# A change to a kernel

A Trainium2 kernel in raw Bass. Each change is traced through the code before it is run; then its result is given, and at the end why.

## The inputs

From the reference program:

~~~python
kernel_name = 'mk_flamingo_gated_d1_seqx_r8_35eb1a'
~~~

The reference program's inputs, by name, type and shape:

~~~text
x: float32 [32, 128, 128]
ctx_1024: float32 [32, 128, 128]
g_xattn: float32 [1]
g_ffn: float32 [1]
L0_ffn_in_proj_w: float32 [384, 128]
L0_ffn_in_proj_b: float32 [384]
L0_ffn_out_proj_w: float32 [128, 128]
L0_ffn_out_proj_b: float32 [128]
L0_ffn_gate_w: float32 [8, 128]
L0_ffn_gate_b: float32 [8]
L0_ffn_expert_w: float32 [8, 128, 128]
L0_ffn_expert_b: float32 [8, 128]
L0_ffn_ln1_w: float32 [128]
L0_ffn_ln1_b: float32 [128]
L0_ffn_ln2_w: float32 [128]
L0_ffn_ln2_b: float32 [128]
~~~

## The kernel

This version passes the check below. Parts that the changes do not touch are left out, as marked.

~~~python
from contextlib import ExitStack
import numpy as np
import concourse.bass as bass
from concourse import mybir
ALU = mybir.AluOpType
ACT = mybir.ActivationFunctionType
AX_X = mybir.AxisListType.X
F32 = mybir.dt.float32
BF16 = mybir.dt.bfloat16
P = 128
B = 32
H = 16
D = P // H
HS = H // 2
NE = 8
HALF = NE // 2
G = 2
W = G * P
GROUPS = B // G
TILES = G * 4
HEADS = 4
RING = 4
PARTS = 3
SLOTS = 7
Q_PART = (0, 1, 0, 1, 0, 1, 2)
K_PART = (0, 1, 2, 0, 1, 2, 0)
STACK = SLOTS + 1
LAG = 13
AV_LAG = LAG + 2
U_COPY = AV_LAG + 4
U_TURN = U_COPY + 1
U_NORM = U_COPY + 2
U_ADD = U_COPY + 3
UNITS = 2 * GROUPS
# ... lines 35 to 41 stand in the diff
SCALE = float(D) ** -0.5
EPS = 1e-5
MASKED = -1e30
def gated_block_kernel(nc, x, ctx_in, g_x, g_f, wq_t, wk_t, wv_t, wo_t, bq, bk, bv, bo,
# ... lines 46 to 48 left out
    with es:
# ... lines 50 to 53 left out
        idf = sb("idf", [P, P])
        idb = sb("idb", [P, P], BF16)
        mqk = sb("mqk", [P, P], BF16)
        mkq = sb("mkq", [P, P], BF16)
# ... lines 58 to 61 left out
        gwt = sb("gwt", [P, NE]); gbb = sb("gbb", [P, NE])
# ... lines 63 to 68 left out
        x_all = sb("x_all", [P, B, P]); c_all = sb("c_all", [P, B, P])
        xn2_all = sb("xn2_all", [P, B, P]); att_all = c_all
        qk = [sb(f"qk{i}", [P, HS, 2, W], BF16) for i in range(RING)]
# ... lines 72 to 84 left out
        mts = [sb(f"mts{i}", [P, P], BF16) for i in range(2)]
        pt = [sb(f"pt{i}", [P, HEADS, P]) for i in range(4)]
        us = [sb(f"us{i}", [P, W]) for i in range(2)]
# ... lines 88 to 90 left out
        s_bank = [ps(f"s_bank{i}", [P, 512]) for i in range(2)]
        st_bank = [ps(f"st_bank{i}", [P, 512]) for i in range(2)]
        u_bank = [ps(f"u_bank{i}", [P, 512]) for i in range(2)]
        t_bank = ps("t_bank", [P, 512])
        m_bank = ps("m_bank", [P, 512])
        m_bank_b = m_bank[:, :].bitcast(BF16)
# ... lines 97 to 109 left out
        mrow = [sem(f"max_rows_written{b}") for b in range(2)]
        st = sem("scores_t"); ex = sem("exponentials"); av_s = sem("av")
        ucopy = sem("u_copied"); ut = sem("u_transposed"); rec_s = sem("reciprocal"); norm = sem("normalised")
# ... lines 113 to 119 left out
        def seq_at(n, delay):
            q, r = divmod(n - delay, 4)
            return q if r == 0 and is_seq(q) else None
# ... lines 123 to 129 left out
        def high_parts(u):
            return u + 1 if u < GROUPS else 2 * (u + 1) - GROUPS
# ... lines 132 to 148 left out
        def later_constants(sp, first, end):
# ... lines 150 to 154 left out
            for i in range(first, end):
                if i < 11:
                    dst, src = whole[i]
                    sp.dma_start(dst[:, :], src).then_inc(c_late, 16)
                elif i < 18:
                    dst, src = rows[i - 11]
                    row(sp, dst[:, :], src, c_late)
                elif i < 20:
                    dst, src = columns[i - 18]
# ... lines 164 to 166 left out
                elif i < LATER - 1:
                    half, k = divmod(i - 20, 2)
                    dst, src = ((bqs, bq), (bks, bk))[k]
                    sp.dma_start(dst[64 * half:64 * half + 64, :],
                                 src.rearrange("(d hs half o) -> half d hs o", hs=HS, half=2, o=1)[half],
                                 allow_slow_non_contiguous=True).then_inc(c_late, 16)
        def stack_parts(queue, u, last_part):
            i = u % RING
            for slot in range(SLOTS):
                rq, rk = Q_PART[slot], K_PART[slot]
# ... lines 177 to 182 stand in the diff
                if 0 <= u < UNITS:
                    if u >= RING:
                        sp.wait_ge(st, (u - RING + 1) * TILES)
                    sp.dma_start(qk[u % RING][SLOTS:P:8, :, 0, :], qrow[in_y(u)][:, :]).then_inc(stk[u % RING], 16)
                    sp.wait_ge(h0_s, high_parts(u))
                    stack_parts(sp, u, 0)
                    if u >= 1:
                        sp.wait_ge(h1_s, u + 1)
                        stack_parts(sp, u, 1)
                    sp.wait_ge(h2_s, u + 1)
                    stack_parts(sp, u, 2)
                if AHEAD <= s + 7 < GROUPS:
                    load_inputs(sp, s + 7)
                if 0 <= s <= 8:
# ... lines 197 to 203 stand in the diff
                    pool.wait_ge(ln, rows_done(u - 2))
                by = 1.0 / SCALE ** 2 if in_x(u) else 1.0
                pool.tensor_scalar(ve[u % 2][:, :], mv[u % 2][:, :, 1], by, EPS * by,
                                   ALU.mult, ALU.add).then_inc(rstd_s, 1)
# ... lines 208 to 251 left out
            def max_split(q):
# ... lines 253 to 257 left out
                if q >= 2:
                    pool.wait_ge(mt, q - 1)
                pool.tensor_scalar(to[:, :, 0, :], whole, 1.0, 0.0, ALU.mult, ALU.add).then_inc(ms, 1)
# ... lines 261 to 263 left out
                pool.tensor_scalar(to[:, :, 1, :], rest, 1.0, 0.0, ALU.mult, ALU.add).then_inc(ms, 1)
                pool.wait_ge(ms, 4 * q + 3)
                pool.tensor_tensor(to[:, :, 2, :], rest, to[:, :, 1, :], ALU.subtract).then_inc(ms, 1)
# ... lines 267 to 273 stand in the diff
                q = seq_at(n, 4)
                if q is not None:
                    max_split(q)
                q = seq_at(n, U_ADD)
                if q is not None and q < B:
# ... lines 279 to 297 left out
                if in_x(s + 3):
                    if t == 5:
# ... lines 300 to 306 stand in the diff
                    pe.wait_ge(perm, u + 1)
                    srcs = [xp[u % 2][:, 0, :], xp[u % 2][:, 1, :], cp[u % 2][:, 0, :], cp[u % 2][:, 1, :]]
                else:
                    pe.wait_ge(rope, (u - GROUPS + 1) * 4)
                    srcs = [xr[:, 0, :], xr[:, 1, :], one(xn2_all, u * G), one(xn2_all, u * G + 1)]
                if u > GROUPS:
                    pe.wait_ge(vy, u - GROUPS)
                elif u >= 1:
                    pe.wait_ge(r_s, high_parts(u - 1))
                for i, a in enumerate(srcs):
                    ins = pe.transpose(t_bank[:, i * P:(i + 1) * P], a, idf[:, :])
                ins.then_inc(tr, 1)
            def project(u):
                pe.wait_ge(txr_s, u - GROUPS + 1)
                pe.matmul(t_bank[:, 0:W], wqp[:, :], txr[:, 0:W], start=True, stop=True)
                pe.matmul(t_bank[:, W:2 * W], wkp[:, :], txr[:, 0:W], start=True, stop=True).then_inc(proj, 1)
            def project_v(u):
                pe.wait_ge(r_s, high_parts(u))
                for b in range(G):
                    ins = pe.matmul(t_bank[:, b * P:(b + 1) * P], txr[:, (G + b) * P:(G + b + 1) * P], wv[:, :],
                                    start=True, stop=True)
                ins.then_inc(vproj, 1)
            def triangle(bank, mask, block, half):
                rows = slice(64 * half, 64 * half + 64)
                outs = slice(64 * block, 64 * block + 64)
                to = bank[outs, :].rearrange("p (j k) -> p j k", j=HEADS)[:, :, outs]
                pe.matmul(to, idb[rows, rows], mask[rows, rows].unsqueeze(1).broadcast_to([64, HEADS, 64]),
                          start=True, stop=False, skip_group_check=True)
            def product(bank, n, j, keys_first, quarters):
                u, t = divmod(n, TILES)
                b, r, half = t // 4, (t % 4) // 2, t % 2
                rows = slice(64 * half, 64 * half + 64)
                q = qk[u % RING][rows, HEADS * r + j, 0, b * P:(b + 1) * P]
                k = qk[u % RING][rows, HEADS * r + j, 1, b * P:(b + 1) * P]
                fixed, moving = (k, q) if keys_first else (q, k)
                to = bank[:, j * P:(j + 1) * P]
                masked = in_y(u)
                for outs in (slice(0, 64), slice(64, P)) if quarters else (slice(0, P),):
                    ins = pe.matmul(to[outs, :], fixed[:, outs], moving,
                                    start=not masked, stop=True, skip_group_check=masked)
                return ins
            def scores(n, m):
# ... lines 349 to 363 left out
                for i in range(2):
                    if mask_n:
                        triangle(s_bank[n % 2], mqk, i, n % 2)
                    if mask_m:
                        triangle(st_bank[m % 2], mkq, i, m % 2)
                for j in range(HEADS):
                    if n is not None:
                        ins = product(s_bank[n % 2], n, j, False, quarters)
                        if j == HEADS - 1:
                            ins.then_inc(sc, 1)
                    if m is not None:
# ... lines 375 to 380 stand in the diff
                pe.wait_ge(ex, m + 1)
                if t == 0:
                    if in_y(u):
                        pe.wait_ge(vy, u - GROUPS + 1)
                    else:
                        pe.wait_ge(vx, u + 1)
                if t % 4 == 0 and m >= TILES:
                    pe.wait_ge(norm, m // 4 - 1)
                for j in range(HEADS):
                    h = 2 * (HEADS * r + j) + half
                    v = vaug[u % RING][:, b, h, 16 * (1 - half):16 * (1 - half) + 32]
                    ins = pe.matmul(u_bank[b][32 * j:32 * j + 32, r * P:(r + 1) * P], v, pt[m % 4][:, j, :],
                                    start=half == 0, stop=half == 1, skip_group_check=True)
                ins.then_inc(av_s, 1)
            def transpose_max(q):
# ... lines 396 to 401 stand in the diff
                for r in range(2):
# ... lines 403 to 409 stand in the diff
                    pe.wait_ge(c_idb, 16)
# ... lines 411 to 413 left out
                q = seq_at(n, 6)
                if q is not None:
                    transpose_max(q)
                tile_n = n if 0 <= n < LAST_TILE else None
                tile_m = n - LAG if 0 <= n - LAG < LAST_TILE else None
                if tile_n is not None or tile_m is not None:
# ... lines 420 to 426 stand in the diff
                    transpose_inputs(s + 2)
                if in_y(s + 2):
                    if t == 0:
                        transpose_inputs(s + 2)
                    if t == 2:
# ... lines 432 to 438 stand in the diff
                else:
                    act.wait_ge(proj, u - GROUPS + 1)
                if u >= 2:
                    act.wait_ge(stk[(u - 2) % RING], stacked(u - 2))
                if in_x(u):
                    act.activation(part[u % 2][:, 0:2 * PARTS:PARTS, :],
                                   t_bank[:, :].rearrange("c (o t) -> c o t", o=2), ACT.Copy).then_inc(h0_s, 1)
# ... lines 446 to 454 left out
            def values(u):
                act.wait_ge(x_in[u % AHEAD], 32 * (u // AHEAD + 1))
                if u >= RING:
                    act.wait_ge(av_s, (u - RING + 1) * TILES)
                else:
                    act.wait_ge(c_val[u], 1)
                act.activation(vaug[u % RING][:, :, :, 16:16 + D],
                               pair(c_all, u).rearrange("k b (h d) -> k b h d", d=D), ACT.Copy).then_inc(vx, 1)
            def exp(m):
# ... lines 464 to 470 stand in the diff
                if q >= 2:
# ... lines 472 to 485 stand in the diff
                    for dst, src, by in ((wqp, wq, SCALE), (wkp, wk, 1.0)):
                        act.activation(dst[:, :].rearrange("i (half d hs) -> i half d hs", half=2, hs=HS),
                                       src[:, :].rearrange("i (d hs half) -> i half d hs", half=2, hs=HS),
                                       ACT.Copy, scale=by).then_inc(c_w, 1)
                    act.activation(bqsc[:, :], bqs[:, :], ACT.Copy, scale=SCALE).then_inc(c_w, 1)
                    act.wait_ge(c_w, 3)
                q = seq_at(n, 6)
                if q is not None:
# ... lines 494 to 500 stand in the diff
                    values(s)
# ... lines 502 to 506 left out
                if in_y(s + 2):
                    if t == 1:
# ... lines 509 to 515 stand in the diff
                else:
                    dve.wait_ge(res, (u - GROUPS + 1) * G)
                if u >= 2:
                    dve.wait_ge(ln, rows_done(u - 2))
                if in_y(u - 2):
                    dve.wait_ge(ln2, u - 2 - GROUPS + 1)
                for b in range(G):
                    dve.bn_stats(stats[u % 2][:, b, :], one(x_all, u * G + b)).then_inc(stat, 1)
# ... lines 524 to 559 left out
            def maxima(n):
                q, t = divmod(n, 4)
                r, half = t // 2, t % 2
# ... lines 563 to 565 left out
                first = HS * half + HEADS * r
# ... lines 567 to 569 left out
            def normalise(q):
                b = q % 2
                view = u_bank[b][:, W:2 * W].rearrange("q (h w) -> q h w", w=16)
                dve.wait_ge(ut, q + 1)
                dve.reciprocal(rec[b][:, :], view[:, :, D]).then_inc(rec_s, 1)
                dve.wait_ge(rec_s, q + 1)
                rb = rec[b][:, :].unsqueeze(2).broadcast_to([P, H, D])
                if q >= B:
                    dve.tensor_tensor(one(att_all, q).rearrange("q (h d) -> q h d", d=D),
                                      view[:, :, 0:D], rb, ALU.mult).then_inc(norm, 1)
                else:
                    if q >= 2:
                        dve.wait_ge(res, q - 1)
# ... lines 583 to 589 stand in the diff
                if s == LATE_STEP + 2 and t == 0:
                    dve.wait_ge(c_late, 16 * LATER)
# ... lines 592 to 598 stand in the diff
                    if t == 0:
                        normalised(s + 2)
# ... lines 601 to 604 left out
                if n == FIRST_SLOT + 5:
# ... lines 606 to 614 left out
                if in_y(s + 2):
                    if t == 4:
# ... lines 617 to 622 stand in the diff
            pool.tensor_tensor(r_out, v_eps, mhalf[:, :], ALU.pow).then_inc(semaphore, 1)
        def two(name, shape):
            return [sb(f"{name}{i}", shape) for i in range(2)]
        zo_t = two("z_att_t", [P, W])
        zh = two("z_h", [P, G, P])
# ... lines 628 to 630 left out
        zx1t = two("z_x1_t", [P, W])
        zl = sb("z_logit", [P, G, NE]); zm = sb("z_max", [P, G]); zp = sb("z_exps", [P, G, NE])
# ... lines 633 to 643 left out
        z_gate = sem("z_gate_steps"); z_exp = sem("z_gate_exp"); z_gt = sem("z_gates_transposed")
        z_gtc = sem("z_gates_t_copied"); z_y = [sem(f"z_experts{k}") for k in range(2)]; z_yg = sem("z_experts_gated"); z_yp = sem("z_gated_pairs_summed"); z_yb = sem("z_expert_bias")
        z_acc = sem("z_accumulated"); z_all = sem("z_all_summed_steps"); z_rs2 = sem("z_rstd2_steps"); z_y2s = sem("z_normalised2")
        z_fin = sem("z_final_steps"); z_xb = sem("z_residual_biased"); z_yw = sem("z_weighted"); z_yo = sem("z_closed_by_vector"); z_out = sem("z_stored"); z_tail = [sem(f"z_tail_stored{i}") for i in range(2)]
        H1 = 1 + 2 * G
        GATE = 11
        ACC = G * HALF
# ... lines 651 to 659 stand in the diff
            return 0 <= c - lag < GROUPS
        def zpair(t, g):
            return t[:, g * G:(g + 1) * G, :]
        def z_sp(sp):
            def body(s, c):
                if in_z(c, 5) and s - 5 < LAST - 1:
                    sp.wait_ge(z_fin, (s - 4) * FIN)
                    if c > 5:
                        sp.wait_ge(z_out, (s - 5) * 16)
                    sp.dma_start(out.rearrange("b s d -> s b d")[:, (s - 5) * G:(s - 4) * G, :],
                                 zo[(c - 5) % 2][:, :, :]).then_inc(z_out, 16)
            z_steps(body)
            sp.wait_ge(z_out, 16 * (LAST - 1))
# ... lines 673 to 678 stand in the diff
                    ins = pe.transpose(t_bank[:, b * P:(b + 1) * P], one(att_all, g * G + b), idf[:, :])
                ins.then_inc(z_ot, 1)
# ... lines 681 to 686 stand in the diff
                    dst = m_bank[:, b * P:(b + 1) * P]
                    ins = pe.matmul(dst, zo_t[i][:, b * P:(b + 1) * P], wo[:, :], start=True, stop=True)
                ins.then_inc(z_proj, 1)
# ... lines 690 to 711 stand in the diff
                    else:
                        pe.wait_ge(z_yg, g)
                for b in range(G):
                    ins = pe.matmul(e_bank[b][k][:, :], zx1t[i][:, b * P:(b + 1) * P],
                                    ewt[:, k * 512:(k + 1) * 512], start=True, stop=True)
                ins.then_inc(z_y[k], 1)
# ... lines 718 to 731 stand in the diff
                                    start=False, stop=e == HALF // 2 - 1)
                ins.then_inc(z_yb, 1)
            def last_gated_sum(g, gc):
                dst = t_bank[:, 0:W]
                pe.wait_ge(z_x1c, GROUPS)
                for e in range(HALF):
# ... lines 738 to 741 left out
                    ins = pe.matmul(dst.rearrange("q (b d) -> q b d", b=G), idf[:, :], zyg[:, :, e, :],
                                    start=e == 0, stop=e == HALF - 1)
                ins.then_inc(z_yb, 1)
            def body(s, c):
# ... lines 746 to 751 left out
                if in_z(c, 2):
                    gates_t(s - 2, c - 2)
                    if s - 2 == LAST:
# ... lines 755 to 757 left out
                if in_z(c, 0):
                    project(s, c)
# ... lines 760 to 766 stand in the diff
                act.wait_ge(z_ot, g + 1)
                if gc >= 2:
                    act.wait_ge(z_proj, g - 1)
                act.activation(zo_t[i][:, :], t_bank[:, 0:W], ACT.Copy).then_inc(z_otc, 1)
            def copy_x1(g, gc):
                i = gc % 2
                act.wait_ge(z_nt, g + 1)
                if gc >= 2:
                    act.wait_ge(z_y[1], g - 1)
                act.activation(zx1t[i][:, :], t_bank[:, 0:W], ACT.Identity, bias=l1bc[:, :],
                               scale=l1wc[:, :]).then_inc(z_x1c, 1)
# ... lines 778 to 784 left out
            def gates_exp(g, gc):
                act.wait_ge(z_gate, g * GATE + 2)
                for b in range(G):
                    ins = act.activation(zp[:, b, :], zl[:, b, :], ACT.Exp, bias=zm[:, b:b + 1])
                ins.then_inc(z_exp, 1)
            def copy_gates(g, gc):
                i = gc % 2
# ... lines 792 to 798 stand in the diff
                act.wait_ge(z_y[1], g + 1)
                if gc >= 1:
                    act.wait_ge(z_yp, g)
                for b in range(G):
                    for e in range(HALF):
                        ins = act.activation(zyg[:, b, e, :], e_bank[b][1][:, e * P:(e + 1) * P], ACT.Copy,
                                             scale=zg[i][:, b, HALF + e:HALF + e + 1])
                ins.then_inc(z_yg, 1)
            def gate_last_experts(g, gc):
# ... lines 808 to 811 left out
                for e in range(HALF):
                    for b in range(G):
                        ins = act.activation(zyg[:, b, e, :], e_bank[b][1][:, e * P:(e + 1) * P], ACT.Copy,
                                             scale=zg[i][:, b, HALF + e:HALF + e + 1])
                    ins.then_inc(z_yg, 1)
            def body(s, c):
# ... lines 818 to 823 left out
                if in_z(c, 4) and s - 4 < LAST - 1 and s - 2 < LAST:
                    normalise2(s - 4, c - 4)
                if in_z(c, 2):
                    copy_gates(s - 2, c - 2)
                if s - 2 == LAST:
                    normalise2(s - 4, c - 4)
                if in_z(c, 1):
# ... lines 831 to 848 stand in the diff
                for b in range(G):
                    dve.bn_stats(zst[i][:, b, :], zh[i][:, b, :]).then_inc(z_h, 1)
                dve.wait_ge(z_h, g * H1 + 1 + G)
                for b in range(G):
                    dve.bn_aggr(zmv[i][:, b, :], zst[i][:, b, :]).then_inc(z_h, 1)
            def normalise1(g, gc):
                i = gc % 2
                dve.wait_ge(z_rs, (g + 1) * 2)
                if gc >= 2:
                    dve.wait_ge(z_nt, g - 1)
                    dve.wait_ge(z_x1, (g - 2) * 2 + 1)
                for b in range(G):
                    dve.tensor_scalar(zn[i][:, b, :], zh[i][:, b, :], zmv[i][:, b, 0:1], zrs[i][:, b:b + 1],
                                      ALU.subtract, ALU.mult).then_inc(z_n, 1)
            per_seq = [P, G, NE]
# ... lines 864 to 870 stand in the diff
            def gating(g, gc):
                i = gc % 2
                k = g * GATE
                dve.wait_ge(z_exp, g + 1)
                for b in range(G):
                    dve.max(z8[:, b, :], zp[:, b, :]).then_inc(z_gate, 1)
                dve.tensor_reduce(zs[:, :], zp[:, :, :], AX_X, ALU.add).then_inc(z_gate, 1)
# ... lines 878 to 889 left out
            def experts(g, gc):
                i = gc % 2
                k = g * ACC
                dve.wait_ge(z_x1, (g + 1) * 2)
                dve.wait_ge(z_gate, (g + 1) * GATE)
                dve.wait_ge(z_y[0], g + 1)
                if gc >= 2:
                    dve.wait_ge(z_all, (g - 2) * ALL + 1)
                for e in range(HALF):
                    for b in range(G):
                        if e >= 1:
                            dve.wait_ge(z_acc, k + (e - 1) * G + b + 1)
                        dve.scalar_tensor_tensor(
                            out=zacc[i][e % 2][:, b, :], in0=e_bank[b][0][:, e * P:(e + 1) * P],
                            scalar=zg[i][:, b, e:e + 1], in1=zacc[i][(e + 1) % 2][:, b, :] if e else zx1[i][:, b, :],
                            op0=ALU.mult, op1=ALU.add).then_inc(z_acc, 1)
            def gated_pairs(g, gc):
# ... lines 907 to 909 left out
                dve.tensor_tensor(zyp[:, :, :, :], zyg[:, :, 0:HALF // 2, :], zyg[:, :, HALF // 2:HALF, :],
# ... lines 911 to 917 stand in the diff
                    dve.wait_ge(z_y2s, g * G)
                dve.wait_ge(z_acc, (g + 1) * ACC)
                dve.tensor_tensor(y[:, :, :], bank[:, 0:W].rearrange("q (b d) -> q b d", b=G),
                                  zacc[gc % 2][(HALF - 1) % 2][:, :, :], ALU.add).then_inc(z_all, 1)
# ... lines 922 to 941 left out
            def body(s, c):
# ... lines 943 to 952 left out
                if in_z(c, 0):
                    attention_sum(s, c)
                if in_z(c, 3):
                    all_experts(s - 3, c - 3)
                    if s - 3 == LAST - 1:
                        weigh(LAST - 1)
                    if s - 3 == LAST:
# ... lines 960 to 966 stand in the diff
                pool.wait_ge(z_n, (g + 1) * G)
                pool.tensor_tensor(zw[:, :, :], zn[i][:, :, :], l1w[:, :].unsqueeze(1).broadcast_to([P, G, P]),
                                   ALU.mult).then_inc(z_x1, 1)
                pool.wait_ge(z_x1, g * 2 + 1)
                if gc >= 2:
                    pool.wait_ge(z_acc, (g - 2) * ACC + G)
                pool.tensor_tensor(zx1[i][:, :, :], zw[:, :, :], l1b[:, :].unsqueeze(1).broadcast_to([P, G, P]),
                                   ALU.add).then_inc(z_x1, 1)
# ... lines 975 to 984 left out
            def factor1(g, gc):
                i = gc % 2
                pool.wait_ge(z_h, (g + 1) * H1)
                if gc >= 2:
                    pool.wait_ge(z_n, (g - 1) * G)
                rstd_of(pool, zmv[i][:, :, 1], zve[i][:, :], zrs[i][:, :], z_rs, g * 2)
# ... lines 991 to 1000 left out
            def body(s, c):
                if in_z(c, 1):
                    x1(s - 1, c - 1)
                if s - 3 == LAST:
                    factor2(s - 3, c - 3)
                if in_z(c, 5) and s - 5 < LAST - 1:
                    final(s - 5, c - 5)
                if in_z(c, 0):
# ... lines 1009 to 1016 stand in the diff
        @block.sync
        def _(sp):
            load_one(sp, 0, x_all, x)
            sp.dma_start(idf[:, :], ident).then_inc(c_idf, 16)
            load_one(sp, 1, x_all, x)
            sp.dma_start(idb[:, :], identb).then_inc(c_idb, 16)
            sp.wait_ge(c_rows, ROW_SETS)
# ... lines 1024 to 1031 left out
        def _(pool):
# ... lines 1033 to 1035 left out
            for t in mst[1]:
                for half in range(2):
                    pool.memset(t[0:64, 64 * half + 32:64 * half + 40], 1.0).then_inc(c_mst, 1)
# ... lines 1039 to 1059 stand in the diff
            for k, g in enumerate((g_x, g_f)):
                row(act, gates[:, k:k + 1], g, c_gates)
# ... lines 1062 to 1070 stand in the diff
            for t in [krow] + qrow:
                dve.memset(t[:, :], 0.0).then_inc(c_zero, 1)
            dve.memset(ebs[:, :], 0.0).then_inc(c_two, 1)
            dve.wait_ge(c_zero, ROW_ZEROS)
            for half in range(2):
                dve.memset(krow[64 * half:64 * half + 24, :], 1.0).then_inc(c_rows, 1)
# ... lines 1077 to 1085 stand in the diff
    from concourse.bass_utils import run_bass_kernel_spmd as _run
    a = {k: np.asarray(v) for k, v in inputs.items()}
# ... lines 1088 to 1117 left out
~~~

## The check

Each version is built for the chip and then run in the instruction-level simulator with its race detector on. The run must end, and the outputs must be finite and agree with the reference within bounds. A version can fail by a data race, a semaphore race, a deadlock, NaN or inf, wrong values, a read of memory that it has not written, or a refusal by the build. The simulator fills memory that was never written with NaN and refuses most reads of bytes that still belong to an earlier tile. The race detector takes semaphore waits and drains, with what follows from them, as order. Queue order serves between TensorE's matmuls and transposes, except in the row-tile case below; on another engine it does not order a compute instruction's write after an earlier compute instruction's read, whatever the distance. It also counts as data races, when nothing orders them, two engines on one PSUM bank and 32-partition quadrant, reads included; two matmuls from different row tiles of one tiling mode into one bank and quadrant; and two Pool instructions in which different Q7 cores both read or both write the same 16 partitions, the cores being counted from each operand's start partition. A wait on an engine's compute instruction covers its earlier compute instructions. Most reads of SBUF or PSUM bytes last written under another tensor's name are refused, padding included.

## Change 1, to the kernel above

~~~diff
--- before.py
+++ after.py
@@ -35,7 +35,10 @@
 SEQS = UNITS * G
 LAST_TILE = UNITS * TILES
 FIRST_SLOT = -3 * TILES
-END_SLOT = LAST_TILE + AV_LAG + 8
+PAIRED = LAST_TILE + 1 - LAG
+DRAIN = LAST_TILE + 1
+DRAINS = 8
+WHOLE = PAIRED // 4 - 2
 AHEAD = 4
 LATER = 25
 LATE_STEP = 12
@@ -177,6 +180,15 @@
                 if max(rq, rk) == last_part:
                     queue.dma_start(qk[i][slot:P:8, :, :, :],
                                     part[u % 2][:, rq:PARTS + rk + 1:PARTS + rk - rq, :]).then_inc(stk[i], 16)
+        def max_row(q):
+            return qk[(q // G) % RING][SLOTS:P:8, :, 0, (q % G) * P:(q % G + 1) * P]
+        def transposed_bank(m):
+            if m < PAIRED:
+                return st_bank[m % 2]
+            return (s_bank, st_bank)[(m - PAIRED) // 2 % 2][m % 2]
+        def seq_between(n, delay):
+            q = seq_at(n, delay)
+            return q if q is not None and q <= WHOLE else None
         def sp_attention(sp):
             for s in range(FIRST_SLOT // TILES, UNITS):
                 u = s + 2
@@ -197,7 +209,11 @@
                     later_constants(sp, 2 * s, 2 * s + 2)
                 elif 9 <= s <= 10:
                     later_constants(sp, 4 * s - 18, min(4 * s - 14, LATER))
-        def pool_attention(pool):
+            q = SEQS - 1
+            sp.wait_ge(mts_s, SEQS)
+            sp.wait_ge(mrow[q % 2], 16 * (q // 2))
+            sp.dma_start(max_row(q), mts[q % 2][:, :]).then_inc(mrow[q % 2], 16)
+        def pool_attention(pool, early):
             def deviation(u):
                 pool.wait_ge(stat, (u + 1) * 4)
                 if u >= 2:
@@ -267,7 +283,7 @@
             def add_residual(q):
                 pool.wait_ge(norm, q + 1)
                 pool.tensor_tensor(one(x_all, q), one(x_all, q), ao[q % 2][:, :], ALU.add).then_inc(res, 1)
-            for n in range(FIRST_SLOT, END_SLOT):
+            for n in range(FIRST_SLOT, DRAIN):
                 s, t = divmod(n, TILES)
                 if s == LATE_STEP + 1 and t == 0:
                     pool.wait_ge(c_late, 16 * LATER)
@@ -300,7 +316,10 @@
                         deviation(s + 3)
                     if t == 6:
                         permute_context(s + 3)
-        def pe_attention(pe):
+                early(n)
+            for n in range(DRAIN, DRAIN + DRAINS):
+                early(n)
+        def pe_attention(pe, early):
             def transpose_inputs(u):
                 if in_x(u):
                     pe.wait_ge(ln, (u + 1) * G)
@@ -375,6 +394,21 @@
                         ins = product(st_bank[m % 2], m, j, True, quarters)
                         if j == HEADS - 1:
                             ins.then_inc(st, 1)
+            def scores_of_two(m):
+                if m % 4 == 0:
+                    pe.wait_ge(mrow[m // 4 % 2], 16 * (m // 8 + 1))
+                if m == PAIRED:
+                    pe.wait_ge(mx, LAST_TILE)
+                else:
+                    pe.wait_ge(ex, m - 2)
+                for i in range(2):
+                    for half in range(2):
+                        triangle(transposed_bank(m + half), mkq, i, half)
+                for j in range(HEADS):
+                    for half in range(2):
+                        ins = product(transposed_bank(m + half), m + half, j, True, True)
+                        if j == HEADS - 1:
+                            ins.then_inc(st, 1)
             def av(m):
                 u, t = divmod(m, TILES)
                 b, r, half = t // 4, (t % 4) // 2, t % 2
@@ -396,6 +430,8 @@
                 pe.wait_ge(ms, 4 * q + 4)
                 if q >= 1:
                     pe.wait_ge(mts_s, q)
+                if q >= SEQS - 2:
+                    pe.wait_ge(z_h, (q - SEQS + 2) * H1 + 1)
                 pe.transpose(m_bank_b[:, 0:P], mst[q >= B][q % 2][:, :], idb[:, :]).then_inc(mt, 1)
             def transpose_u(q):
                 pe.wait_ge(ucopy, q + 1)
@@ -403,7 +439,7 @@
                     ins = pe.transpose(u_bank[q % 2][:, W + r * P:W + (r + 1) * P], us[q % 2][:, r * P:(r + 1) * P],
                                        idf[:, :])
                 ins.then_inc(ut, 1)
-            for n in range(FIRST_SLOT, END_SLOT):
+            for n in range(FIRST_SLOT, DRAIN):
                 s, t = divmod(n, TILES)
                 if n == 0:
                     pe.wait_ge(c_krow, 16 * RING)
@@ -420,7 +456,7 @@
                     scores(tile_n, tile_m)
                 if 0 <= n - AV_LAG < LAST_TILE:
                     av(n - AV_LAG)
-                q = seq_at(n, U_TURN)
+                q = seq_between(n, U_TURN)
                 if q is not None:
                     transpose_u(q)
                 if in_x(s + 2) and t == 1:
@@ -432,7 +468,22 @@
                         project(s + 2)
                     if t == 5:
                         project_v(s + 2)
-        def act_attention(act):
+                early(n)
+            for d in range(DRAINS):
+                n, m = DRAIN + d, PAIRED + 2 * d
+                if m < LAST_TILE:
+                    scores_of_two(m)
+                if d == 0:
+                    transpose_max(SEQS - 1)
+                if n == 4 * WHOLE + U_TURN:
+                    transpose_u(WHOLE)
+                early(n)
+                if d % 2 == 1:
+                    transpose_u(WHOLE + 1 + d // 2)
+                if m - 2 < LAST_TILE:
+                    av(m - 2)
+                    av(m - 1)
+        def act_attention(act, early):
             def high_part(u):
                 if in_x(u):
                     act.wait_ge(tr, u + 1)
@@ -464,7 +515,7 @@
                 act.wait_ge(st, m + 1)
                 if m >= 4:
                     act.wait_ge(av_s, m - 3)
-                act.activation(pt[m % 4][:, :, :].rearrange("k j q -> k (j q)"), st_bank[m % 2][:, :],
+                act.activation(pt[m % 4][:, :, :].rearrange("k j q -> k (j q)"), transposed_bank(m)[:, :],
                                ACT.Exp).then_inc(ex, 1)
             def copy_max(q):
                 act.wait_ge(mt, q + 1)
@@ -472,14 +523,13 @@
                     act.wait_ge(mrow[q % 2], 16 * (q // 2))
                 act.activation(mts[q % 2][:, :], m_bank_b[:, 0:P], ACT.Copy).then_inc(mts_s, 1)
                 act.wait_ge(mts_s, q + 1)
-                act.dma_start(qk[(q // G) % RING][SLOTS:P:8, :, 0, (q % G) * P:(q % G + 1) * P],
-                              mts[q % 2][:, :]).then_inc(mrow[q % 2], 16)
+                act.dma_start(max_row(q), mts[q % 2][:, :]).then_inc(mrow[q % 2], 16)
             def copy_u(q):
                 act.wait_ge(av_s, 4 * q + 4)
                 if q >= 2:
                     act.wait_ge(ut, q - 1)
                 act.activation(us[q % 2][:, :], u_bank[q % 2][:, 0:W], ACT.Copy).then_inc(ucopy, 1)
-            for n in range(FIRST_SLOT, END_SLOT):
+            for n in range(FIRST_SLOT, DRAIN):
                 s, t = divmod(n, TILES)
                 if s == LATE_STEP and t == TILES - 1:
                     act.wait_ge(c_late, 16 * LATER)
@@ -494,7 +544,7 @@
                     copy_max(q)
                 if 0 <= n - LAG < LAST_TILE:
                     exp(n - LAG)
-                q = seq_at(n, U_COPY)
+                q = seq_between(n, U_COPY)
                 if q is not None:
                     copy_u(q)
                 if in_x(s) and t == 4:
@@ -509,7 +559,14 @@
                         copy_inputs_t(s + 2)
                     if t == 3:
                         high_part(s + 2)
-        def dve_attention(dve):
+                early(n)
+            for n in range(DRAIN, DRAIN + DRAINS):
+                m = PAIRED + 2 * (n - DRAIN)
+                if m < LAST_TILE:
+                    exp(m)
+                    exp(m + 1)
+                early(n)
+        def dve_attention(dve, early):
             def statistics(u):
                 if in_x(u):
                     dve.wait_ge(x_in[u % AHEAD], 32 * (u // AHEAD + 1))
@@ -583,7 +640,15 @@
                     dve.scalar_tensor_tensor(out=ao[b][:, :].rearrange("q (h d) -> q h d", d=D),
                                              in0=view[:, :, 0:D], scalar=tg[:, 0:1], in1=rb,
                                              op0=ALU.mult, op1=ALU.mult).then_inc(norm, 1)
-            for n in range(FIRST_SLOT, END_SLOT):
+            def copy_max(q):
+                dve.wait_ge(mt, q + 1)
+                dve.wait_ge(mrow[q % 2], 16 * (q // 2))
+                dve.tensor_copy(mts[q % 2][:, :], m_bank_b[:, 0:P]).then_inc(mts_s, 1)
+            def copy_u(q):
+                dve.wait_ge(av_s, 4 * q + 4)
+                dve.wait_ge(ut, q - 1)
+                dve.tensor_copy(us[q % 2][:, :], u_bank[q % 2][:, 0:W]).then_inc(ucopy, 1)
+            for n in range(FIRST_SLOT, DRAIN):
                 s, t = divmod(n, TILES)
                 if n == TILES:
                     dve.wait_ge(c_tanh, 1)
@@ -592,7 +657,7 @@
                     dve.wait_ge(c_w, 3)
                 if 0 <= n < LAST_TILE:
                     maxima(n)
-                q = seq_at(n, U_NORM)
+                q = seq_between(n, U_NORM)
                 if q is not None:
                     normalise(q)
                 if in_x(s + 2):
@@ -617,6 +682,18 @@
                         rest_of_high(s + 2)
                     if t == 7:
                         values(s + 2)
+                early(n)
+            for d in range(DRAINS):
+                n = DRAIN + d
+                if n == 4 * WHOLE + U_NORM:
+                    normalise(WHOLE)
+                if d == 0:
+                    copy_max(SEQS - 1)
+                early(n)
+                if d % 2 == 0:
+                    copy_u(WHOLE + 1 + d // 2)
+                else:
+                    normalise(WHOLE + 1 + d // 2)
         def rstd_of(pool, v_in, v_eps, r_out, semaphore, k):
             pool.tensor_scalar(v_eps, v_in, 1.0, EPS, ALU.mult, ALU.add).then_inc(semaphore, 1)
             pool.wait_ge(semaphore, k + 1)
@@ -651,9 +728,13 @@
         ALL = 1 + 2 * G
         FIN = 2
         LAST = GROUPS - 1
+        e_bank = [[s_bank[0], st_bank[0]], [s_bank[1], st_bank[1]]]
         def z_steps(body):
-            for s in range(GROUPS + 6):
+            for s in range(3, GROUPS + 6):
                 body(s, s)
+        def logit_columns(g):
+            first = 0 if g else W
+            return (u_bank[0] if g else t_bank)[:, first:first + G * NE]
         def late(g):
             return int(g == LAST)
         def in_z(c, lag):
@@ -673,6 +754,10 @@
         def z_pe(pe):
             def transpose_att(g, gc):
                 i = gc % 2
+                pe.wait_ge(norm, B + (g + 1) * G)
+                if gc == 0:
+                    pe.wait_ge(vy, GROUPS)
+                    pe.wait_ge(r_s, high_parts(UNITS - 1))
                 if gc >= 2:
                     pe.wait_ge(z_x1c, g - 1)
                 for b in range(G):
@@ -681,6 +766,8 @@
             def project(g, gc):
                 i = gc % 2
                 pe.wait_ge(z_otc, g + 1)
+                if gc <= 2:
+                    pe.wait_ge(mts_s, min(SEQS - 2 + gc, SEQS))
                 if gc >= 1:
                     pe.wait_ge(z_h, (g - 1) * H1 + 1)
                 for b in range(G):
@@ -690,22 +777,29 @@
             def transpose_n(g, gc):
                 i = gc % 2
                 pe.wait_ge(z_n, (g + 1) * G)
-                pe.wait_ge(z_otc, min(g + 2, GROUPS))
+                pe.wait_ge(z_otc, min(g + 2, GROUPS) if g != 1 else 2)
+                if gc == 1:
+                    pe.wait_ge(z_x1c, 1)
+                    pe.wait_ge(z_gate, 1)
                 for b in range(G):
                     ins = pe.transpose(t_bank[:, b * P:(b + 1) * P], zn[i][:, b, :], idf[:, :])
                 ins.then_inc(z_nt, 1)
             def logits(g, gc):
                 i = gc % 2
                 pe.wait_ge(z_x1c, g + 1)
+                if gc == 1:
+                    pe.wait_ge(norm, SEQS - 1)
                 if gc >= 1:
                     pe.wait_ge(z_gate, (g - 1) * GATE + 1)
                     pe.wait_ge(z_gtc, g)
                 for b in range(G):
-                    ins = pe.matmul(u_bank[1][:, b * NE:(b + 1) * NE], zx1t[i][:, b * P:(b + 1) * P], gwt[:, :],
+                    ins = pe.matmul(logit_columns(g)[:, b * NE:(b + 1) * NE], zx1t[i][:, b * P:(b + 1) * P], gwt[:, :],
                                     start=True, stop=True)
                 ins.then_inc(z_lg, 1)
             def experts(g, gc, k):
                 i = gc % 2
+                if gc == 0:
+                    pe.wait_ge(ex, LAST_TILE if k else LAST_TILE - 2)
                 if gc >= 1:
                     if k == 0:
                         pe.wait_ge(z_acc, g * ACC)
@@ -718,14 +812,18 @@
             def gates_t(g, gc):
                 i = gc % 2
                 pe.wait_ge(z_gate, (g + 1) * GATE)
-                pe.transpose(u_bank[1][0:G * NE, W:W + P], zg[i][:, :, :].rearrange("q b e -> q (b e)"), idf[:, :]).then_inc(z_gt, 1)
+                if gc == 0:
+                    pe.wait_ge(norm, SEQS - 1)
+                pe.transpose(u_bank[0][0:G * NE, W:W + P], zg[i][:, :, :].rearrange("q b e -> q (b e)"), idf[:, :]).then_inc(z_gt, 1)
             def gated_sum(g, gc):
                 i = gc % 2
                 pe.wait_ge(z_gtc, g + 1)
                 pe.wait_ge(z_yp, g + 1)
+                if gc == 0:
+                    pe.wait_ge(norm, SEQS)
                 if gc >= 1:
                     pe.wait_ge(z_all, (g - 1) * ALL + 1)
-                dst = u_bank[0][:, 0:W]
+                dst = u_bank[1][:, 0:W]
                 pe.matmul(dst, zgt[i][:, :], ebs[:, :], start=True, stop=False)
                 for e in range(HALF // 2):
                     ins = pe.matmul(dst.rearrange("q (b d) -> q b d", b=G), idf[:, :], zyp[:, :, e, :],
@@ -760,7 +858,32 @@
                 if in_z(c, 1):
                     logits(s - 1, c - 1)
                     experts(s - 1, c - 1, 0)
-            z_steps(body)
+            def early(n):
+                if n == DRAIN - 10:
+                    transpose_att(0, 0)
+                if n == DRAIN - 6:
+                    project(0, 0)
+                if n == DRAIN - 5:
+                    transpose_att(1, 1)
+                if n == DRAIN - 2:
+                    transpose_n(0, 0)
+                    project(1, 1)
+                if n == DRAIN:
+                    logits(0, 0)
+                if n == DRAIN + 2:
+                    transpose_n(1, 1)
+                if n == DRAIN + 6:
+                    experts(0, 0, 0)
+                if n == DRAIN + 7:
+                    experts(0, 0, 1)
+                    transpose_att(2, 2)
+                    gates_t(0, 0)
+            def steps():
+                project(2, 2)
+                logits(1, 1)
+                experts(1, 1, 0)
+                z_steps(body)
+            return early, steps
         def z_act(act):
             def copy_att(g, gc):
                 i = gc % 2
@@ -792,7 +915,7 @@
                 act.wait_ge(z_gt, g + 1)
                 if gc >= 2:
                     act.wait_ge(z_yb, g - 1)
-                act.activation(zgt[i][:, :], u_bank[1][0:G * NE, W:W + P], ACT.Copy).then_inc(z_gtc, 1)
+                act.activation(zgt[i][:, :], u_bank[0][0:G * NE, W:W + P], ACT.Copy).then_inc(z_gtc, 1)
             def gate_experts(g, gc):
                 i = gc % 2
                 act.wait_ge(z_gate, (g + 1) * GATE)
@@ -831,18 +954,36 @@
                     copy_x1(s - 1, c - 1)
                 if in_z(c, 2) and s - 2 < LAST:
                     gate_experts(s - 2, c - 2)
-            z_steps(body)
-            for i in range(2):
-                g = LAST - 1 + i
-                act.wait_ge(z_yo, (i + 1) * G)
-                act.dma_start(out.rearrange("b s d -> s b d")[:, g * G:(g + 1) * G, :],
-                              zo[2 + i][:, :, :]).then_inc(z_tail[i], 16)
-            for i in range(2):
-                act.wait_ge(z_tail[i], 16)
+            def early(n):
+                if n == DRAIN - 9:
+                    copy_att(0, 0)
+                if n == DRAIN - 4:
+                    copy_att(1, 1)
+                if n == DRAIN - 1:
+                    copy_x1(0, 0)
+                if n == DRAIN + 2:
+                    gates_exp(0, 0)
+                if n == DRAIN + 3:
+                    copy_x1(1, 1)
+                if n == DRAIN + 7:
+                    copy_att(2, 2)
+                    copy_gates(0, 0)
+                    gate_experts(0, 0)
+            def steps():
+                z_steps(body)
+                for i in range(2):
+                    g = LAST - 1 + i
+                    act.wait_ge(z_yo, (i + 1) * G)
+                    act.dma_start(out.rearrange("b s d -> s b d")[:, g * G:(g + 1) * G, :],
+                                  zo[2 + i][:, :, :]).then_inc(z_tail[i], 16)
+                for i in range(2):
+                    act.wait_ge(z_tail[i], 16)
+            return early, steps
         def z_dve(dve):
             def attention_sum(g, gc):
                 i = gc % 2
                 dve.wait_ge(z_proj, g + 1)
+                dve.wait_ge(biased, g + 1)
                 dve.tensor_tensor(zh[i][:, :, :], m_bank[:, 0:W].rearrange("q (b d) -> q b d", b=G),
                                   zpair(xn2_all, g), ALU.add).then_inc(z_h, 1)
                 dve.wait_ge(z_h, g * H1 + 1)
@@ -864,7 +1005,7 @@
             def shift_logits(g, gc):
                 k = g * GATE
                 dve.wait_ge(z_lg, g + 1)
-                dve.tensor_tensor(zl[:, :, :], u_bank[1][:, 0:G * NE].rearrange("q (b e) -> q b e", b=G),
+                dve.tensor_tensor(zl[:, :, :], logit_columns(g).rearrange("q (b e) -> q b e", b=G),
                                   gbb[:, :].unsqueeze(1).broadcast_to(per_seq), ALU.add).then_inc(z_gate, 1)
                 dve.wait_ge(z_gate, k + 1)
                 dve.tensor_reduce(zm[:, :], zl[:, :, :], AX_X, ALU.max, negate=True).then_inc(z_gate, 1)
@@ -911,7 +1052,7 @@
                                   ALU.add).then_inc(z_yp, 1)
             def all_experts(g, gc):
                 k = g * ALL
-                bank = t_bank if g == LAST else u_bank[0]
+                bank = t_bank if g == LAST else u_bank[1]
                 y = zsum[late(g)]
                 dve.wait_ge(z_yb, g + 1)
                 if 1 <= g < LAST:
@@ -960,7 +1101,24 @@
                         close(LAST - 1)
                         weigh(LAST)
                         close(LAST)
-            z_steps(body)
+            def early(n):
+                if n == DRAIN - 5:
+                    attention_sum(0, 0)
+                if n == DRAIN - 3:
+                    normalise1(0, 0)
+                if n == DRAIN - 1:
+                    attention_sum(1, 1)
+                if n == DRAIN + 1:
+                    shift_logits(0, 0)
+                    normalise1(1, 1)
+                if n == DRAIN + 4:
+                    gating(0, 0)
+                if n == DRAIN + 6:
+                    experts(0, 0)
+            def steps():
+                attention_sum(2, 2)
+                z_steps(body)
+            return early, steps
         def z_pool(pool):
             def x1(g, gc):
                 i = gc % 2
@@ -1009,8 +1167,27 @@
                     factor1(s, c)
                 if in_z(c, 3) and s - 3 < LAST:
                     factor2(s - 3, c - 3)
-            z_steps(body)
-        e_bank = [[s_bank[0], s_bank[1]], [st_bank[0], st_bank[1]]]
+            def early(n):
+                if n == DRAIN - 18:
+                    for t in (l2w, l2b):
+                        pool.tensor_scalar(t[:, :], t[:, :], tg[:, 1:2], 0.0, ALU.mult, ALU.add).then_inc(c_l2, 1)
+                    pool.wait_ge(c_l2, 2)
+                g = n - DRAIN + 17
+                if 0 <= g < GROUPS:
+                    pool.tensor_tensor(zpair(x_all, g), zpair(x_all, g), l2b[:, :].unsqueeze(1).broadcast_to([P, G, P]),
+                                       ALU.add).then_inc(z_xb, 1)
+                if n == DRAIN - 4:
+                    factor1(0, 0)
+                if n == DRAIN - 2:
+                    x1(0, 0)
+                if n == DRAIN:
+                    factor1(1, 1)
+                if n == DRAIN + 2:
+                    x1(1, 1)
+            def steps():
+                factor1(2, 2)
+                z_steps(body)
+            return early, steps
         ROW_ZEROS = 3
         ROW_SETS = 10
         block = es.enter_context(nc.Block())
@@ -1039,21 +1216,15 @@
             value_columns(pool, 3)
             pool.wait_ge(c_mst, 4)
             pool.wait_ge(c_half, 1)
-            pool_attention(pool)
-            for t in (l2w, l2b):
-                pool.tensor_scalar(t[:, :], t[:, :], tg[:, 1:2], 0.0, ALU.mult, ALU.add).then_inc(c_l2, 1)
-            pool.wait_ge(c_l2, 2)
-            for g in range(GROUPS):
-                pool.tensor_tensor(zpair(x_all, g), zpair(x_all, g), l2b[:, :].unsqueeze(1).broadcast_to([P, G, P]),
-                                   ALU.add).then_inc(z_xb, 1)
-            z_pool(pool)
+            early, last_steps = z_pool(pool)
+            pool_attention(pool, early)
+            last_steps()
         @block.tensor
         def _(pe):
             pe.wait_ge(c_idf, 16)
-            pe_attention(pe)
-            pe.wait_ge(norm, SEQS)
-            pe.wait_ge(mts_s, SEQS)
-            z_pe(pe)
+            early, last_steps = z_pe(pe)
+            pe_attention(pe, early)
+            last_steps()
         @block.scalar
         def _(act):
             load_one(act, 0, c_all, ctx_in)
@@ -1062,9 +1233,9 @@
             load_one(act, 1, c_all, ctx_in)
             act.wait_ge(c_gates, 32)
             act.activation(tg[:, :], gates[:, :], ACT.Tanh).then_inc(c_tanh, 1)
-            act_attention(act)
-            act.wait_ge(norm, SEQS)
-            z_act(act)
+            early, last_steps = z_act(act)
+            act_attention(act, early)
+            last_steps()
         @block.vector
         def _(dve):
             dve.memset(mhalf[:, :], -0.5).then_inc(c_half, 1)
@@ -1077,9 +1248,9 @@
                 for b in range(G):
                     dve.memset(krow[64 * half + 32:64 * half + 40, b * P + 64:(b + 1) * P], MASKED).then_inc(c_rows, 1)
                     dve.memset(qrow[1][64 * half + 32:64 * half + 40, b * P:b * P + 64], 1.0).then_inc(c_rows, 1)
-            dve_attention(dve)
-            dve.wait_ge(biased, GROUPS)
-            z_dve(dve)
+            early, last_steps = z_dve(dve)
+            dve_attention(dve, early)
+            last_steps()
 def kernel(**inputs):
     import ml_dtypes
     import concourse.bacc as _bacc
~~~

### Trace

1. Inventory, in diff order.
   - Constants: END_SLOT goes. LAST_TILE=256, so PAIRED=244, DRAIN=257, DRAINS=8, WHOLE=59.
   - Helpers: `max_row`, `transposed_bank` (s_bank/st_bank alternation from tile 244), `seq_between`.
   - SP: stores the last max row, q=63, on mrow[1].
   - Pool, PE, ACT, DVE attention: loops end at 256, eight drain trips follow, and `early(n)` hooks are added.
   - PE: `scores_of_two`, and a z_h wait in `transpose_max` for q=62, 63.
   - DVE: `copy_max(63)` (mts, mts_s) and `copy_u(60..63)` (us, ucopy).
   - Tail: e_bank regrouped, logits(0) in t_bank columns 256:272, later logits and gates in u_bank[0], gated sums in u_bank[1], `z_steps` from 3, early pieces of groups 0 to 2.
   - Blocks: the norm, mts_s and biased waits between the two phases go; finer waits enter.

2. Coverage of the drain. Main tiles reach m=n-13=243 and av reaches 241. Trip d=0 does scores 244, 245 and av 242, 243; d=5 does scores 254, 255; d=6 does av 254, 255; d=7 does neither. `transpose_max(62)` is at n=254 and 63 at d=0. ACT's `copy_u(59)` is at 255, `transpose_u(59)` at 256 in the main loop (the d test `n == 256` never fires, so there is no double), and `normalise(59)` at 257 by the drain test. Copies 60..63 fall at d=0,2,4,6, turns and normalisations at d=1,3,5,7. Each occurs once.

3. Banks of `scores_of_two`. m=244 uses s_bank after `mx` 256, so every maxima read is done. m=246 uses st_bank after ex≥244, which covers exp(243). m=248 reuses s_bank after ex≥246, covering 244 and 245; m=254 waits ex≥252, covering 250 and 251. Do two row tiles meet in one bank? Half 0 always takes index 0 and half 1 index 1, as `scores` did. Each triangle clears only its own two quadrants before its products accumulate or overwrite, as the Trainium skill's PSUM page describes for start bits, so values hold.

4. Max rows. m=244 needs mrow[1]≥496 (q=61), m=248 needs mrow[0]≥512 (q=62), m=252 needs mrow[1]≥512 (q=63, by SP). SP waits mts_s≥64 and mrow[1]≥496 before its DMA, so the increments of two queues cannot mix. DVE's mts_s increment follows mt≥64, whose PE transpose waited mts_s≥63: ACT's last one comes first. The mts[1] rewrite follows the q=61 DMA.

5. ucopy changes owner from ACT (60th) to DVE (61st). DVE runs `normalise(59)` first, waiting ut≥60, which needs ucopy≥60. Order is fixed. `copy_u(60)` has av_s≥244 (av(243), d=0) and ut≥59 for us[0].

6. u banks. av(244) in u_bank[1] waits norm≥60; av(248) in u_bank[0] norm≥61; av(252) norm≥62. Each follows the DVE read of that bank. rec[1] in normalise(61): copy_u(61) waits av_s≥248, beyond av(244), which waited norm≥60; the DVE write after its own earlier read is therefore ordered.

7. m_bank is shared by max transposes and projections. project(0) waits mts_s≥62; transpose_max(62) waits z_h≥1; project(1) waits mts_s≥63; transpose_max(63) waits z_h≥6; project(2) waits mts_s≥64 and z_h≥6. The alternation is complete, with every reader finished before the next write.

8. t_bank. transpose_att(0) waits vy≥16 and r_s≥48. transpose_att(1) follows project(0), which waited z_otc≥1. transpose_n(0) waits z_otc≥2. logits(0) waits z_x1c≥1. transpose_n(1) waits z_x1c≥1 and z_gate≥1, so both ACT and DVE reads are done. transpose_att(2) has only `pe.wait_ge(z_x1c, g - 1)`, i.e. 1, while copy_x1(1) still reads t_bank: is that a race? ACT issues copy_x1(1) at DRAIN+3, after exp(251) and before exp(252). PE's experts(0,0,0) at DRAIN+6 waits ex≥254, and a wait on an engine's compute instruction covers its earlier compute instructions. The read is complete; the suspicion falls.

9. Expert banks. k=0 writes both s_bank after ex≥254 (exp 252, 253); k=1 writes st_bank after ex≥256. experts(1,1,0) waits z_acc≥8. DVE reads e_bank[b][0], ACT e_bank[b][1], separate banks.

10. Gates. gates_t(0) waits norm≥63, past normalise(62) on u_bank[0]. logits(1) waits norm≥63 and z_gtc≥1. gated_sum(0) waits norm≥64 for u_bank[1]. Later, gates_t(g) waits z_gate≥11(g+1), past shift_logits(g). No two engines meet there.

11. Deadlock walk. PE 247 → ACT 248 copy_att(0) → PE 251 project(0) → DVE 252 → Pool 253 factor1(0) → DVE 254 normalise1(0) → Pool 255 x1(0) and PE 255 transpose_n(0) → ACT 256 copy_x1(0) → PE 257 logits(0). Branch two: PE 252, ACT 253, PE 255 project(1) (needs copy_max(62) at 254), DVE 256, Pool 257, DVE 258, PE 259, ACT 260. Pool's max_split(63) at 256 needs maxima at DVE 255 and precedes PE's transpose_max(63). For d=1, av(245) needs exp(245), ACT 257, which needs av_s≥242 from PE 256. exp(247) needs av_s≥244 from d=0. At d=6, DVE experts(0) needs PE's early experts, issued before av(254). At d=7, transpose_u(63) needs DVE d=6. No edge points forward.

12. Single buffers. zh[0] in attention_sum(2): z_proj≥3 comes after PE's transpose_n(0), which waited z_n≥2, so normalise1(0) has read it. zw in x1(1): z_n≥4 rests on z_rs≥4 from Pool's factor1(1), issued after x1(0). zl: gating(0) waited z_exp.

13. Pool's early x_all additions at n=240..255 overwrite x_all. Do y-unit layer-norm reads finish first? deviation(31) at n=229 waits stat, covering residual writes and statistics. The exact slot of unit 31's layer-norm reads is left out; Pool's own max split at n=252 waits mt≥61, and the rows of unit 31 enter the scores before its last splits. The explicit wait of `max_split` on maxima is in left-out lines, as is the producer of `biased`, so neither is judged further.

14. Start at step 3. Early calls plus `steps()` supply att 0-2, projections 0-2, n 0-1, logits 0-1, experts 0 (both halves) and 1 (k=0), gates 0, x1 0-1, factor1 0-2. The printed lags agree with these; the other lags are left out. Closures such as z_h, H1 and e_bank are bound before the blocks call them. DVE copies from PSUM to SBUF are legal in both dtypes.

15. Weighing. Every printed hazard closes. The riskiest new access is transpose_att(2) over copy_x1(1) in t_bank, closed by `pe.wait_ge(ex, LAST_TILE if k else LAST_TILE - 2)`. Residual risk lies in left-out schedule slots past 256 and in the x_all order. The forecast is a pass.

Verdict before the run: it passes the check (chance of passing: 84 in 100).

### Result

The version passed the check.

## Why change 1 passed

A near version deadlocked:

~~~text
DeadlockException: Deadlock detected!
simulate(): machine quiescent with 11 timeline(s) still parked — deadlock:
  Core 0: DVE waits for PE, PE waits for DVE.
  Core 0: DVE is stuck at I-12199 (EventSemaphore, just before kernel.py:650): av (Sem155) is 244 and must be >= 248. PE I-8279 (Matmult, kernel.py:426) would add 1, but comes 6 instructions after I-8272, where PE is stuck; 11 more instructions would add to it.
  Core 0: PE is stuck at I-8272 (Matmult, kernel.py:439): u_copied (Sem156) is 60 and must be >= 62. DVE I-12200 (TensorCopy, kernel.py:650) would add 1, but comes 1 instruction after I-12199, where DVE is stuck; 3 more instructions would add to it.
[cut]
~~~

From that version to this one:

~~~diff
--- before.py
+++ after.py
@@ -39,5 +39,5 @@
 DRAIN = LAST_TILE + 1
 DRAINS = 8
-WHOLE = PAIRED // 4 - 1
+WHOLE = PAIRED // 4 - 2
 AHEAD = 4
 LATER = 25
~~~

The fragile place is the hand-over of the last sequences from the four-tile schedule to the drain. `DRAIN` is 257, so the main loops end at n=256. With `WHOLE = PAIRED // 4 - 2` = 59, ACT runs `copy_u(59)` at 236+19=255, PE turns it at 256, and DVE normalises it at 257 by the drain's own test. The drain's `copy_u(WHOLE + 1 + d // 2)` then gives DVE 60, 61, 62 and 63. At d=0 it waits for av 244, which PE's `av(243)` in that same trip supplies before `transpose_u(60)` at d=1.

The near version's `WHOLE` is 60. Its `copy_u(60)` would fall at n=259, past the main loop, and the drain starts at 61, so nobody copies 60. At d=0 DVE waits for av 248. PE has done `av(243)`, leaving av at 244, and at d=1 stops in `transpose_u(61)`, before `av(244)`. It needs `u_copied` 62, and the count is 60. These are the message's numbers: I-12199 and I-8272 wait on each other. The rule comes from the code and the message: each engine issues its queue in order, and each wait here needs an instruction behind the other.

On a chip. No chip run of this version is shown, and a pass in the simulator leaves that open.

The trace in hindsight. The forecast was right. Step 2 decided it: it placed copy, turn and normalisation of 59 at 255, 256 and 257, and 60 to 63 once each in the drain. Step 5 gave the av 244 wait. Step 11 named the matching edge only for 63, not the first one at d=1, where the near version stopped. Step 13 rests on left-out lines: the printed `t == 5` call of `deviation` stands under `in_x(s + 3)`, so n=229 for the y unit 31 is a guess, and mt≥61 reaches only q=60. The pass settles, for the simulator, that doubt about `x_all` and the left-out slots.

To carry over. When a loop is cut short and a drain with another rhythm takes over, work out for each stage which index is last before the cut and first after it, then check on every engine that no wait of the drain needs an instruction queued behind a partner's wait that in turn needs an instruction behind this one.
